# A change to a kernel

A Trainium2 kernel in raw Bass. Each change is traced through the code before it is run; then its result is given, and at the end why.

## The inputs

From the reference program:

~~~python
kernel_name = 'mk_gnn_ffn_d4_gnn_r8_5af5a5'
~~~

The reference program's inputs, by name, type and shape:

~~~text
x: float32 [1250, 512]
src: int32 [20000]
dst: int32 [20000]
edge_attr_4: float32 [20000, 4]
L0_gnn_W: float32 [512, 512]
L0_gnn_b: float32 [512]
L0_ffn_gate_w: float32 [8, 512]
L0_ffn_gate_b: float32 [8]
L0_ffn_w1: float32 [8, 512, 2048]
L0_ffn_b1: float32 [8, 2048]
L0_ffn_w2: float32 [8, 2048, 512]
L0_ffn_b2: float32 [8, 512]
L1_gnn_W: float32 [512, 512]
L1_gnn_W_edge: float32 [4, 512]
L1_gnn_att_src: float32 [4, 128]
L1_gnn_att_dst: float32 [4, 128]
L1_gnn_att_edge: float32 [4, 128]
L1_gnn_bias: float32 [512]
L1_gnn_gamma: float32 [512]
L1_gnn_beta: float32 [512]
L1_ffn_Wr: float32 [512, 8]
L1_ffn_br: float32 [8]
L1_ffn_W1: float32 [8, 512, 256]
L1_ffn_b1: float32 [8, 256]
L1_ffn_W2: float32 [8, 256, 512]
L1_ffn_b2: float32 [8, 512]
L2_gnn_W1: float32 [512, 1024]
L2_gnn_att_src1: float32 [4, 256]
L2_gnn_att_dst1: float32 [4, 256]
L2_gnn_b1: float32 [1024]
L2_gnn_W2: float32 [1024, 1024]
L2_gnn_att_src2: float32 [4, 256]
L2_gnn_att_dst2: float32 [4, 256]
L2_gnn_b2: float32 [1024]
L2_gnn_fcW: float32 [1024, 512]
L2_gnn_fcb: float32 [512]
L2_ffn_gfc1_w: float32 [512, 512]
L2_ffn_gfc1_b: float32 [512]
L2_ffn_gfc2_w: float32 [8, 512]
L2_ffn_gfc2_b: float32 [8]
L2_ffn_W1: float32 [256, 512]
L2_ffn_b1: float32 [256]
L2_ffn_W2: float32 [512, 256]
L2_ffn_b2: float32 [512]
L2_ffn_ln_g: float32 [512]
L2_ffn_ln_b: float32 [512]
L2_ffn_tv_W1: float32 [8, 256, 512]
L2_ffn_tv_b1: float32 [8, 256]
L2_ffn_tv_W2: float32 [8, 512, 256]
L2_ffn_tv_b2: float32 [8, 512]
L2_ffn_tv_ln_g: float32 [8, 512]
L2_ffn_tv_ln_b: float32 [8, 512]
L3_gnn_W_self: float32 [512, 512]
L3_gnn_W_neigh: float32 [512, 512]
L3_gnn_bias: float32 [512]
L3_gnn_gamma: float32 [512]
L3_gnn_beta: float32 [512]
L3_ffn_W_router: float32 [512, 32]
L3_ffn_b_router: float32 [32]
L3_ffn_W_up: float32 [8, 512, 1365]
L3_ffn_b_up: float32 [8, 1365]
L3_ffn_W_down: float32 [32, 1365, 512]
L3_ffn_b_down: float32 [32, 512]
~~~

## The kernel

This version passes the check below. Parts that the changes do not touch are left out, as marked.

~~~python
import math
from contextlib import ExitStack
import concourse.bass as bass
from concourse import mybir
F32 = mybir.dt.float32
BF16 = mybir.dt.bfloat16
F16 = mybir.dt.float16
I32 = mybir.dt.int32
U32 = mybir.dt.uint32
ALU = mybir.AluOpType
ACT = mybir.ActivationFunctionType
AX = mybir.AxisListType.X
ds = bass.ds
N, D, E = 1250, 512, 20000
TP, NT = 125, 10
KC = D // 128
EC = E // TP
BLK, CH = 512, 4
# ... lines 19 to 27 left out
    def up(self, k=1):
        self.count += k
        return self.sem, k
    def at(self, n):
        assert n > 0
        return self.sem, self.base + n
    def now(self):
        return self.sem, self.count
class Env:
    def __init__(self, nc, ctx):
        self.nc, self.ctx, self.sigs, self.k = nc, ctx, {}, 0
    def keep(self, name, shape, dt=F32):
        return self.ctx.enter_context(self.nc.sbuf_tensor(name, shape, dt))
class Stage(ExitStack):
# ... lines 42 to 46 left out
    def sb(self, name, shape, dt=F32):
        return self.enter_context(self.nc.sbuf_tensor(f"{name}_{self.k}", shape, dt))
# ... lines 49 to 57 left out
class Kept:
    def __init__(self, g, ctx):
        self.g, self.nc, self.ctx = g, g.nc, ctx
    def sb(self, name, shape, dt=F32):
        return self.ctx.enter_context(self.nc.sbuf_tensor(f"{name}_kept", shape, dt))
# ... lines 63 to 72 left out
class Chain:
    def __init__(self, eng, sig):
        self.eng, self.sig = eng, sig
    def __call__(self, ins):
        ins.then_inc(*self.sig.up())
        self.eng.wait_ge(*self.sig.now())
        return self.sig.count
def keep_clock(g, out, times):
    for _ in range(times):
        g.nc.tensor.matmul(out, g.identb[:], g.identb[:, None, :].to_broadcast([128, out.shape[1] // 128, 128]),
# ... lines 83 to 189 left out
def prepare(g, edges, x, src, dst, edge_attr, W_edge, att_edge, W0, b0, gate_w, gate_b):
# ... lines 191 to 196 left out
    g.iota = g.keep("iota_nodes", [128, N], F16)
# ... lines 198 to 200 left out
    g.zeros = g.keep("zeros_bf", [1, 512], BF16)
# ... lines 202 to 205 left out
    g.posi = edges.enter_context(nc.sbuf_tensor("edge_slots", [TP, EC], I32))
    g.PS = g.ctx.enter_context(nc.psum_tensor("psum", [128, 8, 512], F32))
# ... lines 208 to 213 left out
    g.tables = SearchTables(g, kept_on, rt.ne, expert_slots(rt.ne)[1] // 2)
    g.recorded = kept_on.sig("records_scattered")
    g.targets = kept_on.sb("slot_targets", [128, NB * CH])
    with Stage(g) as s:
        CT, C, H = s.sb("CT", [128, NT, N]), s.sb("C", [TP, NT, NW]), s.sb("H", [TP, NT, D])
        room, used = CT[:].rearrange("p k n -> p (k n)"), [0]
        def early(parts, *shape):
            n = math.prod(shape)
            ap = room[0:parts, used[0]:used[0] + n]
# ... lines 223 to 233 left out
        pos, posi, low = s.sb("pos", [TP, EC]), g.posi, s.sb("low", [TP, EC], I32)
# ... lines 235 to 262 left out
        placed, sorted_, made = s.sig("one_placed"), s.sig("ones_sorted"), s.sig("slots_turned")
# ... lines 264 to 271 left out
        def sp_program():
# ... lines 273 to 281 left out
            some = none[0:128 - TP, None, :].to_broadcast([128 - TP, NT, D])
# ... lines 283 to 287 left out
            sp.dma_start(g.XS.rearrange("(j p) d -> p j d", p=128),
                         none[:, None, :].to_broadcast([128, g.SB, D])).then_inc(*blank.up(16))
# ... lines 290 to 307 left out
        def pool_program():
            step = Chain(pool, p)
# ... lines 310 to 319 left out
            pool.iota(blkf[:], [[1, NB]], base=0, channel_multiplier=0,
                      allow_small_or_imprecise_dtypes=True).then_inc(*p.up())
            pool.iota(g.iota[:], [[1, N]], base=0, channel_multiplier=0,
                      allow_small_or_imprecise_dtypes=True).then_inc(*p.up())
            pool.iota(g.iota_tp[:], [[1, TP]], base=0, channel_multiplier=0,
                      allow_small_or_imprecise_dtypes=True).then_inc(*p.up())
            pool.iota(g.pcol[:], [[1, 1]], base=0, channel_multiplier=1,
                      allow_small_or_imprecise_dtypes=True).then_inc(*p.up())
            pool.memset(g.zeros[:], 0.0).then_inc(*p.up())
# ... lines 329 to 412 left out
        def dve_positions():
            step = Chain(dve, v)
# ... lines 415 to 418 left out
            for b in range(NT + 1):
                dve.tensor_scalar(ge[:, b, :], dstf[:], float(TP * b), None, ALU.is_ge).then_inc(*v.up())
# ... lines 421 to 429 left out
            dve.nop().then_inc(*counts.up())
            step(dve.tensor_reduce(pos[:], ge[:, 1:NT, :].rearrange("p b c -> p c b"), AX, ALU.add))
            dve.scalar_tensor_tensor(E8[:, :, 1], pos[:], -float(TP), dstf[:], ALU.mult, ALU.add).then_inc(*v.up())
            dve.wait_ge(*p.at(READY))
            dve.wait_ge(*summed.at(1))
            step(dve.tensor_scalar(tot[:], g.PS[0:TP, 5, 0:NT], 1.0, float(BLK - 1), ALU.max, ALU.add))
# ... lines 436 to 440 left out
            step(dve.scalar_tensor_tensor(off[:], off[:], float(BLK), g.PS[0:TP, 4, 0:NT], ALU.mult, ALU.add))
            step(dve.tensor_scalar(off[:], off[:], -1.0, None, ALU.add))
            step(dve.tensor_tensor(off[:, 1:NT], off[:, 1:NT], cum[:, 0:NT - 1, EC - 1], ALU.subtract))
            step(dve.tensor_tensor(cum, cum, off[:, :, None].to_broadcast([TP, NT, EC]), ALU.add))
            step(dve.tensor_tensor(cum, cum, oh, ALU.mult))
            step(dve.tensor_reduce(pos[:], cum.rearrange("p b c -> p c b"), AX, ALU.add))
            step(dve.tensor_copy(posi[:], pos[:]))
# ... lines 448 to 452 left out
            step(dve.scalar_tensor_tensor(pos[:], lowf[:], float(NB * CH), hif[:], ALU.mult, ALU.add))
            step(dve.tensor_copy(posi[:], pos[:]))
            step(dve.tensor_scalar(dnext[:], E8[:, :, 1], 1.0, None, ALU.add))
        def dve_edge_terms():
            step = Chain(dve, v)
# ... lines 458 to 463 left out
            dve.nop().then_inc(*counts.up())
            dve.wait_ge(*summed.at(2))
            step(dve.tensor_scalar(mean[:], g.PS[0:TP, 6, 0:4], 1.0 / E, None, ALU.mult))
        def dve_edge_vectors():
            step = Chain(dve, v)
            dve.wait_ge(*consts.at(48))
            step(dve.tensor_tensor(we, we, att[:, None, :].to_broadcast([128, 4, D]), ALU.mult))
            step(dve.tensor_reduce(g.V[:], we.rearrange("p k (h c) -> p (k h) c", h=4), AX, ALU.add))
            step(dve.tensor_tensor(prod[:], g.V[0:TP, :].rearrange("p (k h) -> p k h", h=4),
                                   mean[:, :, None].to_broadcast([TP, 4, 4]), ALU.mult))
            step(dve.tensor_reduce(g.ae_mean[:], prod[:].rearrange("p k h -> p h k"), AX, ALU.add))
        def dve_onehots(j):
# ... lines 476 to 478 left out
            dve.tensor_tensor(Dh[u][:], g.iota_tp[:, None, :].to_broadcast([128, CH, TP]),
                              order[:, 1, j * CH:(j + 1) * CH, None].to_broadcast([128, CH, TP]),
                              ALU.is_equal).then_inc(*target_hot.up())
            for c in range(CH):
                dve.tensor_scalar(Sh[u][:, c, 0:N], g.iota[:], order[:, 0, j * CH + c:j * CH + c + 1], None,
                                  ALU.is_equal).then_inc(*one.up())
        def dve_counts():
            step = Chain(dve, v)
# ... lines 487 to 506 left out
            for n in range(NT):
                if n >= 2:
                    dve.wait_ge(*sm[n % 2].at(32 * (n // 2)))
                dve.tensor_scalar(mask[n % 2][:], C[:, n, 0:N], 0.0, NEG, ALU.is_equal, ALU.mult).then_inc(*mk.up())
        def dve_place(i):
# ... lines 512 to 514 left out
            dve.tensor_tensor(L[u], g.iota[0:TP, None, 0:128].to_broadcast([TP, BATCH, 128]),
                              lowf[:, cols, None].to_broadcast([TP, BATCH, 128]), ALU.is_equal).then_inc(*placed.up())
            for c in range(BATCH):
                n = BATCH * i + c
                dve.tensor_scalar(R[u][:, c, 0, :], g.iota[0:TP, 0:NB * CH], hif[:, n:n + 1], E8[:, n, 0:1], ALU.is_equal,
                                  ALU.mult).then_inc(*placed.up())
                dve.tensor_scalar(R[u][:, c, 1, :], g.iota[0:TP, 0:NB * CH], hif[:, n:n + 1], dnext[:, n:n + 1],
                                  ALU.is_equal, ALU.mult).then_inc(*placed.up())
        def dve_sort():
# ... lines 524 to 532 left out
            dve.tensor_copy(order[:, 0, :], slots[:, 0, :]).then_inc(*made.up())
            dve.tensor_scalar(order[:, 1, :], slots[:, 1, :], -1.0, None, ALU.add).then_inc(*made.up())
            dve.wait_ge(*made.at(2))
            dve.tensor_copy(g.srcidx[:], order[:, 0, :]).then_inc(*made.up())
            dve.tensor_copy(g.targets[:], order[:, 1, :]).then_inc(*made.up())
        def dve_program():
# ... lines 539 to 544 left out
            dve.wait_ge(*made.at(3))
# ... lines 546 to 553 left out
        def dve_tile(t):
            step, n, one = Chain(dve, v), rt.norm, slice(t, t + 1)
# ... lines 556 to 574 left out
        def act_program():
# ... lines 576 to 585 left out
            act.wait_ge(*made.at(2))
# ... lines 587 to 609 left out
class Router:
    def __init__(self, g, s, W_ap, b_ap, ne, rooms=None, loaded="router_loaded", **norm):
        self.g, self.s, self.ne, self.W_ap, self.b_ap = g, s, ne, W_ap, b_ap
# ... lines 613 to 616 left out
        self.at = list(range(NT))
# ... lines 618 to 620 left out
        self.chosen, self.listed = s.sig("slots_chosen"), s.sig("slots_turned")
# ... lines 622 to 654 left out
    def dve_softmax(self, beside=None):
        dve, step, L, m = self.g.nc.vector, Chain(self.g.nc.vector, self.v), self.L, self.m
        full = [TP, NT, self.ne]
        step(dve.tensor_reduce(m[:], L[:], AX, ALU.max))
        dve.tensor_tensor(L[:], L[:], m[:, :, None].to_broadcast(full), ALU.subtract).then_inc(*self.shifted.up())
# ... lines 660 to 664 left out
        dve.tensor_tensor(L[:], L[:], m[:, :, None].to_broadcast(full), ALU.mult).then_inc(*self.v.up())
        dve.wait_ge(*self.v.now())
    def slots(self, count, keep, WT=None, choice=None):
        s, ne = self.s, self.ne
        self.count, self.kept = count, keep
        self.at = [2 * (t % (NT // 2)) + t // (NT // 2) for t in range(NT)]
# ... lines 671 to 675 left out
        self.sw, self.si = s.sb("slot_w", [count, ne]), s.sb("slot_i", [count, ne], I32)
    def pe_slots(self):
        pe, g, ne = self.g.nc.tensor, self.g, self.ne
# ... lines 679 to 684 left out
        for k, (first, second) in enumerate(((self.val, self.rval), (self.idf, self.rid))):
            pe.transpose(g.PS[0:self.count, k, 0:ne], first[0:ne, :], g.ident[0:ne, 0:ne])
            ins = pe.transpose(g.PS[0:self.count, 2 + k, 0:ne], second[ne:2 * ne, :],
                               g.ident[ne:2 * ne, ne:2 * ne])
        ins.then_inc(*self.listed.up())
    def dve_slots(self):
        dve, step, g, ne, v = self.g.nc.vector, Chain(self.g.nc.vector, self.v), self.g, self.ne, self.v
        WT, ix, val, idf, n = self.WT, self.ix, self.val, self.idf, self.kept
        dve.nop().then_inc(*self.weights.up())
        dve.wait_ge(*self.turned.at(1))
        dve.tensor_copy(WT[:, 0:4 * TP], g.PS[0:2 * ne, 0, 0:4 * TP]).then_inc(*v.up())
        dve.tensor_copy(WT[:, 4 * TP:5 * TP], g.PS[0:2 * ne, 1, 0:TP]).then_inc(*v.up())
        dve.wait_ge(*v.now())
        for i in range(self.count // 8):
            eight = slice(8 * i, 8 * i + 8)
            step(dve.max(val[:, eight], WT))
            dve.max_index(ix[:, eight], val[:, eight], WT).then_inc(*v.up())
            dve.wait_ge(*v.now())
            if i + 1 < self.count // 8:
                step(dve.match_replace(WT, val[:, eight], WT, -2.0))
        dve.tensor_copy(self.rval[ne:2 * ne, 0:n], val[ne:2 * ne, n - 1::-1]).then_inc(*v.up())
        dve.tensor_copy(self.rval[ne:2 * ne, n:], val[ne:2 * ne, n:]).then_inc(*v.up())
        step(dve.tensor_copy(idf[:], ix[:]))
        dve.tensor_scalar(self.rid[ne:2 * ne, 0:n], idf[ne:2 * ne, n - 1::-1], float(N // 2), None,
                          ALU.add).then_inc(*v.up())
        dve.tensor_scalar(self.rid[ne:2 * ne, n:], idf[ne:2 * ne, n:], float(N // 2), None, ALU.add).then_inc(*v.up())
        dve.wait_ge(*v.now())
        dve.nop().then_inc(*self.chosen.up())
        dve.wait_ge(*self.listed.at(1))
        (v0, v1), (t0, t1) = [[g.PS[0:self.count, k + 2 * h, 0:ne] for h in range(2)] for k in range(2)]
        dve.tensor_copy(self.sw[:], v1).then_inc(*v.up())
        step(dve.tensor_copy(self.diff, t1))
        dve.tensor_tensor(self.ge, v0, self.sw[:], ALU.is_ge).then_inc(*v.up())
        step(dve.tensor_tensor(self.diff, t0, self.diff, ALU.subtract))
        dve.tensor_tensor(self.sw[:], v0, self.sw[:], ALU.max).then_inc(*v.up())
        step(dve.tensor_tensor(self.diff, self.diff, self.ge, ALU.mult))
        dve.tensor_tensor(self.si[:], t1, self.diff, ALU.add).then_inc(*v.up())
        dve.wait_ge(*v.now())
# ... lines 723 to 729 left out
class SearchTables:
    SHIFTS = (26, 22, 18, 14, 10, 6, 2, 0)
    VALUES = 6
    def __init__(self, g, s, ne, half):
        self.g, self.ne, self.half = g, ne, half
# ... lines 735 to 737 left out
        self.steps, self.base = s.sb("lane_steps", [128, len(self.SHIFTS)], I32), s.sb("found_bits", [128, 1], I32)
        self.val, self.spare = s.sb("slot_parts", [TP, NT, ne, self.VALUES], BF16), s.sb("spare_rows", [half, 2])
    def dve_program(self, v):
        dve, g, ne, step = self.g.nc.vector, self.g, self.ne, Chain(self.g.nc.vector, v)
# ... lines 742 to 750 left out
        step(dve.tensor_scalar(self.lane[:, 3:4], self.lane[:, 2:3], 0.0, None, ALU.is_equal))
        for r, shift in enumerate(self.SHIFTS[:-1]):
            dve.tensor_scalar(self.steps[:, r:r + 1], self.lane[:, 1:2], float(1 << shift), None,
                              ALU.mult).then_inc(*v.up())
        dve.tensor_copy(self.steps[:, -1:], self.lane[:, 2:3]).then_inc(*v.up())
        dve.tensor_scalar(self.same[:], g.iota[:, 0:ne, None].to_broadcast([128, ne, 16]), self.lane[:, 0:1], None,
                          ALU.is_equal).then_inc(*v.up())
        dve.tensor_scalar(self.lane[:, 4:5], self.lane[:, 1:2], 0.0, None, ALU.is_equal).then_inc(*v.up())
        for h in range(2):
            dve.tensor_scalar(self.spare[:, h:h + 1], g.pcol[0:self.half, :], float(N + h * self.half), None,
                              ALU.add).then_inc(*v.up())
        for t in range(NT):
            dve.memset(self.val[:, t, :, 0:1], float(t)).then_inc(*v.up())
# ... lines 764 to 770 stand in the diff
        self.WT = weights_room[:, 0:N].rearrange("p (b n) -> p b n", b=5)
        self.junk = weights_room[:, N:N + N // 2].bitcast(BF16)
        t = g.tables
        self.same, self.tri, self.ones, self.lane, self.steps = t.same, t.tri, t.ones, t.lane, t.steps
        self.base, self.val, self.spare, self.next = t.base, t.val, t.spare, s.sb("next_bits", [128, 1], I32)
        self.bits, self.digit = s.sb("threshold", [128, 1], I32), s.sb("digit", [128, 1], I32)
        self.cnt, self.cond = s.sb("reach", [128, 1]), s.sb("enough", [128, 1], BF16)
        self.T, self.need = s.sb("lowest", [TP, ne]), s.sb("ties_kept", [TP, ne])
        self.marks = s.sb("over_and_equal", [TP, 2, NT, ne], BF16)
        self.first = s.sb("not_first_tile", [TP, 2 * ne, NT])
# ... lines 781 to 789 stand in the diff
        self.si, self.sj = s.sb("slot_i", [self.half, 2, ne], I32), s.sb("slot_j", [self.half, 2, ne], I32)
        self.sf = s.sb("slot_f", [self.half, ne, 2])
        self.v = s.sig("dve_steps")
        self.ready, self.turned, self.part_in = s.sig("weights_ready"), s.sig("weights_turned"), s.sig("added")
        self.wide = places_room[0][0:TP, 0:NT * ne * 16].rearrange("p (t e i) -> p t e i", t=NT, i=16)
# ... lines 795 to 798 left out
        self.cleared, self.made, self.filled = s.sig("cleared"), s.sig("onehots"), s.sig("slots_chosen")
    def pe_program(self):
        pe, g, ne, R = self.g.nc.tensor, self.g, self.ne, len(self.SHIFTS)
# ... lines 802 to 809 left out
            pe.wait_ge(*self.enough.at(r + 1))
            pe.matmul(g.PS[:, 5, r:r + 1], self.same[:].rearrange("p e i -> p (e i)"), self.cond[:],
                      start=True, stop=True).then_inc(*self.agreed.up())
        pe.wait_ge(*self.found.at(1))
        pe.transpose(g.PS[0:TP, 6, 0:128], self.base[:].bitcast(F32).to_broadcast([128, TP]),
# ... lines 815 to 832 stand in the diff
        act.activation(self.wide[:, 0:5], self.rt.L[:, 0:5, :, None].to_broadcast([TP, 5, self.ne, 16]),
                       ACT.Copy).then_inc(*self.widened[0].up())
        act.wait_ge(*self.turned.at(1))
        act.activation(self.WT[:, 0:2, :], g.PS[:, 0:2, 0:2 * TP], ACT.Copy).then_inc(*self.part_in.up())
    def dve_search(self):
        dve, g, v, SH = self.g.nc.vector, self.g, self.v, self.SHIFTS
        dve.wait_ge(*self.ready.at(1))
        dve.tensor_copy(self.wide[:, 5:NT], self.rt.L[:, 5:NT, :, None].to_broadcast([TP, 5, self.ne, 16])
# ... lines 841 to 846 left out
        step = Chain(dve, v)
        for r, shift in enumerate(SH):
# ... lines 849 to 851 left out
            dve.tensor_scalar(self.cond[:], self.cnt[:], float(self.keep_), self.lane[:, 3:4] if last else
# ... lines 853 to 857 left out
            step(dve.tensor_scalar(self.digit[:], g.PS[:, 5, r:r + 1], -4.0 if last else -1.0,
                                   0.25 if last else float(1 << shift), ALU.add, ALU.mult))
# ... lines 860 to 862 left out
        dve.nop().then_inc(*self.found.up())
    def dve_parts(self):
        dve, L, step = self.g.nc.vector, self.rt.L, Chain(self.g.nc.vector, self.v)
# ... lines 866 to 870 left out
    def dve_places(self):
        dve, g, ne, L = self.g.nc.vector, self.g, self.ne, self.rt.L
        step, full, flat = Chain(dve, self.v), [TP, NT, self.ne], "p a b -> p (a b)"
        dve.wait_ge(*self.spread.at(1))
        step(dve.tensor_copy(self.T[:], g.PS[0:TP, 6, 0:128].rearrange("p (e i) -> p e i", i=16)[:, :, 0]))
        T = self.T[:, None, :].to_broadcast(full)
        dve.tensor_tensor(self.marks[:, 0], L[:], T, ALU.is_gt).then_inc(*self.v.up())
        step(dve.tensor_tensor(self.marks[:, 1], L[:], T, ALU.is_equal))
        dve.nop().then_inc(*self.marked.up())
# ... lines 880 to 886 left out
        step(dve.tensor_tensor_scan(self.cum[:].rearrange(flat), self.first[:].rearrange(flat),
                                    self.tot[:].rearrange(flat), 0.0, ALU.mult, ALU.add))
        dve.tensor_scalar(self.need[:], cum[:, 0, :, NT - 1], -1.0, float(self.keep_), ALU.mult,
# ... lines 890 to 893 left out
        need = self.need[:, :, None].to_broadcast([TP, ne, NT])
        dve.tensor_tensor(self.pos[:], tot[:, 1], need, ALU.min).then_inc(*self.v.up())
        step(dve.tensor_tensor(self.sel[:], tot[:, 1], need, ALU.is_lt))
        dve.tensor_tensor(self.pos[:], self.pos[:], tot[:, 0], ALU.add).then_inc(*self.v.up())
        step(dve.tensor_tensor(self.sel[:], self.sel[:], equal, ALU.mult))
        step(dve.tensor_tensor(self.sel[:], self.sel[:], over, ALU.add))
        step(dve.scalar_tensor_tensor(self.pos[:], self.pos[:], 1.0, self.sel[:], ALU.add, ALU.mult))
        pos = self.pos[:].rearrange("p e t -> p t e")
        dve.tensor_scalar(self.high[:, 0], pos, float(self.half) + 0.5, None, ALU.is_lt).then_inc(*self.v.up())
        step(dve.tensor_scalar(self.high[:, 1], pos, float(self.half) + 0.5, None, ALU.is_gt))
        for h in range(2):
            dve.tensor_tensor(self.vals[:, :, :, h, :], self.val[:], self.high[:, h, :, :, None].to_broadcast(
                [TP, NT, ne, self.VALUES]), ALU.mult).then_inc(*self.v.up())
# ... lines 907 to 926 stand in the diff
        self.ne = ne
        self.cmp, self.low = s.sb("cmp", [TP, NT, ne, ne]), s.sb("low", [TP, ne, ne])
        self.rank, self.rank2 = s.sb("rank", [TP, NT, ne]), s.sb("rank2", [TP, NT, ne])
    def dve_low(self, dve, step):
        step(dve.memset(self.low[:], 1.0))
        for e in range(self.ne):
            step(dve.memset(self.low[:, e, e:self.ne], 0.0))
    def dve_program(self, dve, step, L):
        ne, cmp, low, rank, rank2 = self.ne, self.cmp, self.low, self.rank, self.rank2
        big = [TP, NT, ne, ne]
        other, own = L[:, :, None, :].to_broadcast(big), L[:, :, :, None].to_broadcast(big)
        step(dve.tensor_tensor(cmp[:], other, own, ALU.is_gt))
        step(dve.tensor_reduce(rank[:], cmp[:], AX, ALU.add))
        step(dve.tensor_tensor(cmp[:], other, own, ALU.is_equal))
        step(dve.tensor_tensor(cmp[:], cmp[:], low[:, None, :, :].to_broadcast(big), ALU.mult))
# ... lines 942 to 982 left out
def ffn0(g, w1, b1, w2, b2, attention_weights):
    nc = g.nc
    dve, pe, act, sp, pool = nc.vector, nc.tensor, nc.scalar, nc.sync, nc.gpsimd
    NE, HID = w1.shape[0], w1.shape[2]
    CAP, SL = expert_slots(NE)
    HS, Q = SL // 2, HID // 512
    with Stage(g) as s:
# ... lines 990 to 999 left out
        search = Search(g, s, rt, SL, CAP, token_room[:].rearrange("p u k d -> p (u k d)"),
# ... lines 1001 to 1006 left out
        listed, gathered = s.sig("slots_listed"), [s.sig(f"gathered{u}") for u in range(2)]
# ... lines 1008 to 1012 left out
        FIRST, PER, TERMS, HOTS = 52, 16, 7, 3
        hot = [s.sb(f"hot{u}", [128, CH, TP]) for u in range(HOTS)]
# ... lines 1015 to 1038 left out
        def pool_gather(e):
            if e >= 2:
                pool.wait_ge(*tr.at(e - 1))
            for k in range(2):
                pool.indirect_dma_start(out=xg[e % 2][:, k, :], out_offset=None, in_=g.XND,
                                        in_offset=bass.IndirectOffsetOnAxis(ap=search.si[:, k, e:e + 1], axis=0)
                                        ).then_inc(*gathered[e % 2].up(16))
        def pool_program():
            store_records(g, EARLY, FIRST)
            pool.wait_ge(*listed.at(1))
# ... lines 1049 to 1054 stand in the diff
                if e + 2 < NE:
                    pool_gather(e + 2)
                store_records(g, min(FIRST + PER * e, EC), min(FIRST + PER * (e + 1), EC))
                if e == TERMS - 1:
                    pool.wait_ge(*recorded.at(16 * EC))
                    pool.dma_start(g.rec[:], g.recd.rearrange("(p c) k -> p c k", p=128)).then_inc(*rec_in.up(16))
                pool.wait_ge(*ev.at(4 * (e + 1)))
                for h in range(2):
                    pool.indirect_dma_start(out=g.YP, out_offset=bass.IndirectOffsetOnAxis(
                        ap=search.sj[:, h, e:e + 1], axis=0), in_=wo[e % 2][:, h, :], in_offset=None,
                        compute_op=ALU.add).then_inc(*scattered.up(16))
                pool.wait_ge(*scattered.at(32 * (e + 1)))
                pool.nop().then_inc(*over.up())
# ... lines 1068 to 1087 left out
        def pe_program():
            pe.wait_ge(*biases.at(32))
            pe.transpose(g.PS[:, 7, 0:128], b1r[:], g.ident[:]).then_inc(*b1s.up())
            search.pe_program()
            pe_tokens(0)
            for e in range(NE):
                pe_clear(e)
# ... lines 1095 to 1100 stand in the diff
                    if k == 2 and e + 1 < NE:
                        pe_tokens(e + 1)
                pe_down(e, Q - 1)
            pe_rows(NE - 1)
        def pe_tokens(e):
            u = e % 2
            pe.wait_ge(*gathered[u].at(32 * (e // 2 + 1)))
            if e == 0:
                pe.wait_ge(*listed.at(1))
            elif e >= 2:
# ... lines 1111 to 1116 stand in the diff
                                       xg[u][:, k, c * 128:(c + 1) * 128], g.ident[0:HS, 0:HS])
            ins.then_inc(*tr.up())
        def pe_clear(e):
            pe.wait_ge(*tc.at(e + 1))
            for b in range(2):
                pe.matmul(g.PS[:, 4 + 2 * (e % 2) + b, :], g.zeros[0:1, 0:128], g.zeros[0:1, :], start=True, stop=True)
# ... lines 1123 to 1130 left out
        def act_program():
            act.activation(table_room[:], rt.norm.rs[:], ACT.Exp)
            rt.act_softmax()
            search.act_program()
# ... lines 1135 to 1148 left out
        def dve_edge_terms():
            step = Chain(dve, rt.v)
# ... lines 1151 to 1157 left out
        def act_store_hot(j):
            if j < NB:
                act.wait_ge(*hot_made.at(j + 1))
                act.dma_start(g.DH[j], hot[j % HOTS][:].rearrange("p c n -> p (c n)")
                              ).then_inc(*hot_kept[j % HOTS].up(16))
        def dve_hot(j):
            if j < NB:
                if j >= HOTS:
                    dve.wait_ge(*hot_kept[j % HOTS].at(16 * (j // HOTS)))
                dve.tensor_tensor(hot[j % HOTS][:], g.iota_tp[:, None, :].to_broadcast([128, CH, TP]),
                                  g.targets[:, j * CH:(j + 1) * CH, None].to_broadcast([128, CH, TP]),
                                  ALU.is_equal).then_inc(*hot_made.up())
# ... lines 1170 to 1175 left out
        def dve_program():
            step = Chain(dve, rt.v)
            dve.memset(search.first[:], 1.0).then_inc(*rt.v.up())
            dve.wait_ge(*rt.v.now())
            dve.memset(search.first[:, :, 0:1], 0.0).then_inc(*rt.v.up())
            rt.dve_softmax(rk.dve_low)
            rank, L = rk.dve_program(dve, step, rt.L), rt.L
            dve.wait_ge(*b1s.at(1))
            dve.tensor_copy(b1T[:].rearrange("p e m -> p (e m)"), g.PS[:, 7, 0:128]).then_inc(*b1t.up())
            step(dve.tensor_scalar(rank[:], rank[:], 2.0, None, ALU.is_lt))
            step(dve.tensor_tensor(L[:], L[:], rank[:], ALU.mult))
            step(dve.tensor_scalar(rank[:], rank[:], -1.0, None, ALU.add))
# ... lines 1188 to 1196 stand in the diff
                    dve_edge_terms()
                else:
                    for n in range(per_expert):
                        dve_hot(per_expert * e + n)
# ... lines 1201 to 1212 left out
                for h in range(2):
# ... lines 1214 to 1216 left out
                    dve.tensor_scalar(wo[u][:, h, :], wo[u][:, h, :], search.sw[:, h, e:e + 1], None,
# ... lines 1218 to 1223 left out
def selector(g, s, nh, step):
# ... lines 1225 to 1231 left out
    step(dve.tensor_copy(sel[:], one[:].rearrange("r c h -> r (c h)")[:, :, None].to_broadcast([top, n, TP])))
# ... lines 1233 to 1254 left out
def gnn1_tables(g, s, ACC, AM, cst, term_parts, constants_in, W, bias, gamma, beta, NH, DH):
# ... lines 1256 to 1259 left out
    made, own, heads, terms = s.sig("rows_made"), s.sig("row_steps"), s.sig("row_copied"), s.sig("added")
# ... lines 1261 to 1285 left out
    def pe_program():
# ... lines 1287 to 1294 left out
        for t in range(NT):
# ... lines 1296 to 1307 left out
            ins.then_inc(*made.up())
    def act_program():
# ... lines 1310 to 1317 left out
        for t in range(NT):
# ... lines 1319 to 1321 left out
            act.wait_ge(*made.at(t + 1))
# ... lines 1323 to 1327 left out
    def dve_program():
        step = Chain(dve, v)
# ... lines 1330 to 1339 left out
        for t in range(NT):
            u = t % 3
            dve.wait_ge(*made.at(t + 1))
# ... lines 1343 to 1361 left out
        step(dve.tensor_tensor(M, M, g.ae_mean[:, None, :].to_broadcast([TP, NT, NH]), ALU.add))
# ... lines 1363 to 1367 left out
def gnn1_blocks(g, s, ACC, AM, term_parts, NH, DH):
# ... lines 1369 to 1390 left out
    step = Chain(dve, v)
# ... lines 1392 to 1437 left out
    def dve_onehots(j):
# ... lines 1439 to 1441 left out
        dve.tensor_scalar(DT[j % 2][:], drow[j % 3][0:TP], g.pcol[0:TP, :], None, ALU.is_equal).then_inc(*onehot.up())
# ... lines 1443 to 1481 left out
    def dve_program():
        dve.nop().then_inc(*selected.up())
# ... lines 1484 to 1515 left out
    def pe_look_up(j):
# ... lines 1517 to 1520 left out
        for c in range(CH):
            ins = pe.matmul(g.PS[:, 5, c * WIDE:(c + 1) * WIDE], DT[j % 2][:, c * 128:(c + 1) * 128],
                            am(b)[:, None, :].to_broadcast([TP, WIDE // 8, 8]), start=True, stop=True)
# ... lines 1524 to 1535 left out
    def pe_program():
        pe.matmul(g.PS[:, 4, 0:128], g.zeros[0:1, 0:128], g.zeros[0:1, 0:128], start=True, stop=True)
# ... lines 1538 to 1584 left out
def gnn1_batch_norm(g, s, ACC, cst, NH, DH):
# ... lines 1586 to 1596 left out
    def dve_program():
        step = Chain(dve, v)
        step(dve.tensor_scalar(den[:], acc[:, :, DH], 1e-16, None, ALU.add))
        step(dve.reciprocal(den[:], den[:]))
        for t in range(NT):
            h4 = slice(t * NH, (t + 1) * NH)
            dve.tensor_tensor(O[:, t, :].rearrange("p (h c) -> p h c", c=DH), acc[:, h4, 0:DH],
                              den[:, h4, None].to_broadcast([TP, NH, DH]), ALU.mult).then_inc(*out.up())
# ... lines 1605 to 1616 left out
        step(dve.tensor_tensor(O[:], O[:], rstd[:, None, :].to_broadcast(full), ALU.mult))
# ... lines 1618 to 1636 left out
def ffn1(g, Wr, br, W1, b1, W2, b2):
    nc = g.nc
    dve, pe, act, sp, pool = nc.vector, nc.tensor, nc.scalar, nc.sync, nc.gpsimd
    NE, F = W1.shape[0], W1.shape[2]
    FC = F // 128
    SB, YR = g.SB, 6
    with Stage(g) as s:
        XT, XN = s.sb("XT", [128, KC, N]), s.sb("XN", [TP, NT, D])
# ... lines 1645 to 1648 left out
        before, cum = s.sb("before", [TP, NE, NT]), s.sb("cum", [TP, NE, NT])
        later, tot = s.sb("later_tile", [TP, NE, NT]), s.sb("tot", [TP, NE])
        toti, nblk, cblk = s.sb("toti", [TP, NE], I32), s.sb("nblk", [TP, NE]), s.sb("cblk", [TP, NE])
        off, pos, posi = s.sb("off", [TP, NE]), s.sb("pos", [TP, NT]), s.sb("posi", [TP, NT], I32)
# ... lines 1653 to 1665 left out
        up, up_in, ht, relu = s.sig("up_done"), s.sig("bias_added"), s.sig("turned"), s.sig("activated")
# ... lines 1667 to 1690 left out
        def pool_program():
            step = Chain(pool, p)
# ... lines 1693 to 1697 left out
            pool.iota(blkf[:], [[1, SB]], base=0, channel_multiplier=0,
# ... lines 1699 to 1783 left out
        def dve_places():
            step = Chain(dve, rt.v)
# ... lines 1786 to 1788 left out
            dve.nop().then_inc(*chosen.up())
# ... lines 1790 to 1806 left out
            step(dve.scalar_tensor_tensor(cum[:], off[:, :, None].to_broadcast([TP, NE, NT]), 128.0, cum[:],
                                          ALU.mult, ALU.add))
            step(dve.tensor_tensor(cum[:], cum[:], mask[:].rearrange("p t e -> p e t"), ALU.mult))
            step(dve.tensor_reduce(pos[:], cum[:].rearrange("p e t -> p t e"), AX, ALU.add))
            step(dve.tensor_copy(posi[:], pos[:]))
            dve.nop().then_inc(*placed.up())
# ... lines 1813 to 1816 left out
            dve.nop().then_inc(*experts.up())
# ... lines 1818 to 1834 left out
        def dve_program():
            rt.dve_logits(lambda: rk.dve_low(dve, Chain(dve, rt.v)))
# ... lines 1837 to 1854 left out
def gnn2(g, W1, b1, W2, b2, fcW, fcb):
# ... lines 1856 to 1859 left out
    PS = g.PS
# ... lines 1861 to 1864 left out
    with Stage(g) as s:
# ... lines 1866 to 1868 left out
        ct, psum, RD = [MKF[:, u, :] for u in range(3)], MKF[0:TP, 3, :], MKF[:, 4, :]
# ... lines 1870 to 1891 left out
        mm, half, raw, sm = s.sig("mm"), s.sig("half_done"), s.sig("raw_copied"), s.sig("summed")
# ... lines 1893 to 2036 left out
        def pe_attention(l):
            pe.wait_ge(*hh.at(2 * NT * (l + 1)))
            for h in range(NH):
# ... lines 2040 to 2042 left out
                for k in range(NT):
                    n = l * HK + h * NT + k
                    pe.wait_ge(*pm.at(n + 1))
                    if k == 0:
# ... lines 2047 to 2051 left out
                        pe.matmul(PS[:, 2, :], g.zeros[0:1, 0:128], g.zeros[0:1, :], start=True, stop=True)
                        pe_piece(n, 0, 2)
                        pe_piece(n, 1, 2).then_inc(*mm.up())
                    else:
# ... lines 2056 to 2059 left out
                        if k == NT - 1:
                            ins.then_inc(*half.up())
# ... lines 2062 to 2132 left out
        def act_raw(i):
            h = i % NH
            for c in range(2):
                act.wait_ge(*(half.at(i + 1) if c == 0 else mm.at(NT * (i + 1))))
# ... lines 2137 to 2148 left out
        def act_attention(l):
            first, end = l * HK, (l + 1) * HK
            for n in range(first, end):
                h, k = divmod(n - first, NT)
                if n > first:
                    act_exp(n)
                if n + 2 < end:
                    act_lin(n + 2)
                if l == 0 and n == first + 2:
# ... lines 2158 to 2176 left out
        def dve_max(l):
            step = Chain(dve, v)
# ... lines 2179 to 2182 left out
            for h in range(NH):
# ... lines 2184 to 2199 left out
                dve.nop().then_inc(*ab.up())
# ... lines 2201 to 2234 left out
        def dve_attention(l):
            first, end = l * HK, (l + 1) * HK
            if l:
                dve_first_largest(l)
                dve_weights(first)
            for n in range(first, end):
                h, k = divmod(n - first, NT)
                if n + 1 < end:
# ... lines 2243 to 2245 left out
                if n > first:
# ... lines 2247 to 2253 left out
        def dve_program():
# ... lines 2255 to 2264 left out
            dve.tensor_tensor(g.X[:], g.X[:], fb[:, None, :].to_broadcast([TP, NT, D]), ALU.add).then_inc(*fb_in.up())
# ... lines 2266 to 2276 left out
def ffn2(g, ahead, gfc1, gfc1_b, gfc2, gfc2_b, W1, b1, W2, b2, ln_g, ln_b, tW1, tb1, tW2, tb2, tg, tb):
    nc = g.nc
    dve, pe, act, sp, pool = nc.vector, nc.tensor, nc.scalar, nc.sync, nc.gpsimd
    NE, F = tb1.shape
# ... lines 2281 to 2283 left out
    with Stage(g) as s:
        XT, XN = s.sb("XT", [128, KC, N]), s.sb("XN", [TP + 1, NT, D])
# ... lines 2286 to 2303 left out
        up, relu = s.sig("up_done"), s.sig("activated")
# ... lines 2305 to 2309 left out
        def sp_program():
# ... lines 2311 to 2335 left out
            sp.dma_start(XN[TP:TP + 1, :, :], b2m[:, None, :].to_broadcast([1, NT, D])).then_inc(*b2_in.up(16))
# ... lines 2337 to 2408 left out
        def pool_program():
# ... lines 2410 to 2418 left out
            pool.tensor_tensor(g.X[:], g.X[:], lnb[:, None, :].to_broadcast(full), ALU.add).then_inc(*lnb_in.up())
        def dve_norm_vectors():
            step = Chain(dve, v)
# ... lines 2422 to 2426 left out
        def dve_merge():
            step = Chain(dve, v)
# ... lines 2429 to 2438 left out
            for f in range(FC):
# ... lines 2440 to 2444 left out
                dve.nop().then_inc(*w1_in.up())
# ... lines 2446 to 2448 left out
            dve.nop().then_inc(*w2_in.up())
        def dve_tile(t):
            step = Chain(dve, v)
# ... lines 2452 to 2478 left out
def last_layers(g, out, rooms, ahead, gW, Wr, br, Wu, bu, Wd, bd):
# ... lines 2480 to 2483 left out
    (Wd, Wd_last), NE, F = Wd, bd.shape[0], bu.shape[1]
    NG = bu.shape[0]
    GS = NE // NG
    K = N // NE
    SL = -(-K // 8) * 8
    FM, FR = -(-F // 128), F % 128
    SG = GS * K
# ... lines 2491 to 2495 left out
    with Stage(g) as s:
        XN_all = s.sb("XN", [128, NT, D])
        XN = XN_all[0:TP]
# ... lines 2499 to 2501 left out
        def view(room, parts, at, *shape):
            ap = room[0:parts, at:at + math.prod(shape)]
            return ap.rearrange("p (a b) -> p a b", b=shape[-1])
        ct = [view(flat[i], 128, 0, NT, (t1 - t0) * TP) for i, (t0, t1) in enumerate(GROUPS)]
        S = view(flat[3], TP, 0, NT, D)
        H = view(WU[1][:].rearrange("p a b -> p (a b)"), TP, 0, NT, D)
        xT = [[view(flat[2], 128, NT * 2 * TP + (2 * n + u) * KC * TP, KC, TP) for u in range(2)] for n in range(2)]
        old, spare = g.rec[:].rearrange("p a b -> p (a b)"), g.iota[:].bitcast(F32)
# ... lines 2510 to 2518 left out
        first = Norm(g, s, xn=[XN[:, u, :] for u in range(2)], xT=xT[0])
# ... lines 2520 to 2523 left out
        buT, buL = spare[:, nw + nl + NE:nw + nl + NE + nb], s.sb("buL", [FR, NG])
        rt = Router(g, s, Wr.rearrange("(c p) e -> p c e", p=128), br, NE, dram=g.XND, by="pool", XN=XN, xT=xT[1],
                    tag="_last", names=("rows_squared", "scaled", "rows_centred", "turned", "row_copied", "rows_out"),
                    rooms=(view(spare, 128, 0, KC, NE), spare[0:TP, nw + nl:nw + nl + NE],
                           view(spare, TP, nw, NT, NE)))
        rt.slots(SL, K, old[0:2 * NE, 0:N // 2], [g.iota_tp[0:SL, k * NE:(k + 1) * NE] for k in range(2)])
        norm = rt.norm
        xg, end = XN[0:K, 0:GS, :], XN_all[:, 2 * GS:, :].rearrange("p a d -> p (a d)")
        xgT = view(end, 128, 0, KC, SG)
        half = view(XN_all[:, GS:2 * GS, :].rearrange("p a d -> p (a d)"), 128, 0, FM, SG)
        hT = [[half[:, m, :] for m in range(FM)], [old[:, m * SG:(m + 1) * SG] for m in range(FM - 1)] +
              [end[:, KC * SG:(KC + 1) * SG]]]
        wo = g.X[0:K, 0:2 * GS, :]
        listed, gathered = s.sig("slots_listed"), s.sig("gathered0")
# ... lines 2538 to 2559 left out
        def sp_program():
# ... lines 2561 to 2570 left out
            sp.wait_ge(*first.used.at(NT))
# ... lines 2572 to 2600 left out
        def pe_linear(k, u, xT):
# ... lines 2602 to 2609 left out
            ins.then_inc(*first.used.up())
# ... lines 2611 to 2638 left out
        def dve_take(k, u):
            dve.wait_ge(*first.used.at(k + 1))
# ... lines 2641 to 2646 left out
        def dve_tile(t):
            step = Chain(dve, first.v)
# ... lines 2649 to 2670 left out
        def pool_gather(i):
            if i:
                pool.wait_ge(*tr.at(i))
            for k in range(GS):
                e = GS * i + k
                pool.indirect_dma_start(out=xg[:, k, :], out_offset=None, in_=g.XND,
                                        in_offset=bass.IndirectOffsetOnAxis(ap=rt.si[0:K, e:e + 1], axis=0)
                                        ).then_inc(*gathered.up(16))
        def pool_program():
            pool.wait_ge(*vectors.at(48))
            pool.wait_ge(*first.normed.at(NT))
            pool.tensor_tensor(g.X[:], g.X[:], cst[0:TP, 2:3, :].to_broadcast(full), ALU.add).then_inc(*beta_in.up())
            rt.norm.store(pool)
            pool.wait_ge(*listed.at(1))
# ... lines 2685 to 2701 left out
        def pe_tokens(i):
# ... lines 2703 to 2705 left out
            else:
                pe.wait_ge(*listed.at(1))
# ... lines 2708 to 2785 left out
        def dve_program():
# ... lines 2787 to 2808 left out
            dve.nop().then_inc(*listed.up())
# ... lines 2810 to 2842 left out
def program(nc, A, out):
    with ExitStack() as ctx:
# ... lines 2845 to 2877 left out
        room = between.enter_context(nc.sbuf_tensor("wd_ahead", [128, last_fm, D], F32))
# ... lines 2879 to 2881 left out
        last_layers(g, out, room, [to for to, src in ahead], [A["L3_gnn_" + n] for n in ("bias", "gamma", "beta")],
                    *[A["L3_ffn_" + n] for n in ("W_router", "b_router", "W_up", "b_up")],
                    (A["L3_ffn_W_down"], A["L3_ffn_W_down_last"]), A["L3_ffn_b_down"])
# ... lines 2885 to 2931 left out
~~~

## The check

Each version is built for the chip and then run in the instruction-level simulator with its race detector on. The run must end, and the outputs must be finite and agree with the reference within bounds. A version can fail by a data race, a semaphore race, a deadlock, NaN or inf, wrong values, a read of memory that it has not written, or a refusal by the build. The simulator fills memory that was never written with NaN and refuses most reads of bytes that still belong to an earlier tile.

## Change 1, to the kernel above

~~~diff
--- before.py
+++ after.py
@@ -764,7 +764,7 @@
         dve.memset(self.val[:, :, :, 2:3], 1.0).then_inc(*v.up())
         step(dve.tensor_copy(self.val[:, :, :, 1], g.pcol[0:TP, 0:1, None].to_broadcast([TP, NT, ne])))
 class Search:
-    SHIFTS, VALUES = SearchTables.SHIFTS, SearchTables.VALUES
+    SHIFTS, VALUES, SOON = SearchTables.SHIFTS, SearchTables.VALUES, 6
     def __init__(self, g, s, rt, count, keep, weights_room, places_room):
         self.g, self.rt, self.ne, self.keep_, self.half = g, rt, rt.ne, keep, count // 2
         ne, R = rt.ne, len(self.SHIFTS)
@@ -781,9 +781,10 @@
         self.tot, self.cum = s.sb("tile_sums", [TP, 2 * ne, NT]), s.sb("sums_before", [TP, 2 * ne, NT])
         self.pos, self.sel = s.sb("place", [TP, ne, NT]), s.sb("has_slot", [TP, ne, NT])
         self.high = s.sb("in_second_half", [TP, 2, NT, ne], BF16)
-        size = ne * self.half
-        self.hot = [room[0:TP, 0:NT // 4 * size + size // 2].bitcast(BF16)[:, t * size:(t + 1) * size].rearrange(
-            "p (e n) -> p e n", e=ne) for room in places_room for t in range(NT // 2)]
+        size = NT * self.half
+        spaces = [room[0:TP, 0:2 * size].bitcast(BF16)[:, k * size:(k + 1) * size].rearrange("p (t n) -> p t n", t=NT)
+                  for room in places_room for k in range(4)]
+        self.hot = [spaces[e] if e < self.SOON else spaces[e - self.SOON] for e in range(ne)]
         self.rest = s.sb("weight_rest", [TP, NT, ne])
         self.vals = s.sb("slot_parts_by_half", [TP, NT, ne, 2, self.VALUES], BF16)
         self.sw = s.sb("slot_w", [self.half, 2, ne])
@@ -815,18 +816,22 @@
                      g.ident[:]).then_inc(*self.spread.up())
         pe.matmul(g.PS[0:self.half, 7, :], g.zeros[0:1, 0:self.half], g.zeros[0:1, :], start=True, stop=True)
         pe.wait_ge(*self.marked.at(1))
+        pe.matmul(g.PS[0:self.half, 6, 0:2 * self.VALUES], g.zeros[0:1, 0:self.half], g.zeros[0:1, 0:2 * self.VALUES],
+                  start=True, stop=True)
         marks = self.marks[:].rearrange("p x t e -> p (x t e)")
         pe.matmul(g.PS[0:TP, 0, 0:2 * NT * ne], self.tri[:], marks, start=True, stop=True)
         pe.matmul(g.PS[0:TP, 1, 0:2 * NT * ne], self.ones[:], marks, start=True,
                   stop=True).then_inc(*self.summed.up())
-        width = 2 * self.VALUES
-        for t in range(NT):
-            pe.wait_ge(*self.made.at(t + 1))
-            for e in range(ne):
-                ins = pe.matmul(g.PS[0:self.half, 7, e * width:(e + 1) * width], self.hot[t][:, e, :],
+        self.pe_fill(0, self.SOON)
+    def pe_fill(self, first, end):
+        pe, g, width = self.g.nc.tensor, self.g, 2 * self.VALUES
+        for e in range(first, end):
+            pe.wait_ge(*self.made.at(e + 1))
+            for t in range(NT):
+                ins = pe.matmul(g.PS[0:self.half, 7 if e else 6, e * width:(e + 1) * width], self.hot[e][:, t, :],
                                 self.vals[:, t, e, :, :].rearrange("p h k -> p (h k)"), start=False, stop=True,
                                 skip_group_check=True)
-        ins.then_inc(*self.filled.up())
+            ins.then_inc(*self.filled.up())
     def act_program(self):
         act, g = self.g.nc.scalar, self.g
         act.wait_ge(*self.ready.at(1))
@@ -907,20 +912,25 @@
         step(dve.scalar_tensor_tensor(self.pos[:], self.high[:, 1].rearrange("p t e -> p e t"), -float(self.half),
                                       self.pos[:], ALU.mult, ALU.add))
         step(dve.tensor_scalar(self.pos[:], self.pos[:], -1.0, None, ALU.add))
-        room = [TP, ne, self.half]
-        for t in range(NT):
-            dve.tensor_tensor(self.hot[t][:], g.iota[0:TP, None, 0:self.half].to_broadcast(room),
-                              self.pos[:, :, t:t + 1].to_broadcast(room), ALU.is_equal).then_inc(*self.made.up())
-        dve.wait_ge(*self.filled.at(1))
-        got = g.PS[0:self.half, 7, 0:2 * ne * self.VALUES].rearrange("p (e h k) -> p e h k", h=2, k=self.VALUES)
-        si, sj, sw = [a[:].rearrange("p h e -> p e h") for a in (self.si, self.sj, self.sw)]
-        dve.tensor_scalar(self.sf[:], got[:, :, :, 2], -1.0, 1.0, ALU.mult, ALU.add).then_inc(*self.v.up())
+    def dve_hot(self, e):
+        dve, g, room = self.g.nc.vector, self.g, [TP, NT, self.half]
+        if e >= self.SOON:
+            dve.wait_ge(*self.filled.at(e - self.SOON + 1))
+        dve.tensor_tensor(self.hot[e], g.iota[0:TP, None, 0:self.half].to_broadcast(room),
+                          self.pos[:, e, :, None].to_broadcast(room), ALU.is_equal).then_inc(*self.made.up())
+    def dve_slots(self, e0, e1):
+        dve, g, ne, step = self.g.nc.vector, self.g, self.ne, Chain(self.g.nc.vector, self.v)
+        dve.wait_ge(*self.filled.at(e1))
+        got = g.PS[0:self.half, 7 if e0 else 6, 0:2 * ne * self.VALUES].rearrange("p (e h k) -> p e h k", h=2, k=self.VALUES)
+        got, sf = got[:, e0:e1], self.sf[:, e0:e1]
+        si, sj, sw = [a[:].rearrange("p h e -> p e h")[:, e0:e1] for a in (self.si, self.sj, self.sw)]
+        dve.tensor_scalar(sf, got[:, :, :, 2], -1.0, 1.0, ALU.mult, ALU.add).then_inc(*self.v.up())
         step(dve.tensor_copy(sw, got[:, :, :, 3]))
-        step(dve.tensor_tensor(self.sf[:], self.sf[:], self.spare[:, None, :].to_broadcast([self.half, ne, 2]), ALU.mult))
+        step(dve.tensor_tensor(sf, sf, self.spare[:, None, :].to_broadcast([self.half, e1 - e0, 2]), ALU.mult))
         dve.tensor_tensor(sw, sw, got[:, :, :, 4], ALU.add).then_inc(*self.v.up())
-        step(dve.scalar_tensor_tensor(self.sf[:], got[:, :, :, 0], float(TP), self.sf[:], ALU.mult, ALU.add))
+        step(dve.scalar_tensor_tensor(sf, got[:, :, :, 0], float(TP), sf, ALU.mult, ALU.add))
         dve.tensor_tensor(sw, sw, got[:, :, :, 5], ALU.add).then_inc(*self.v.up())
-        step(dve.tensor_tensor(sj, self.sf[:], got[:, :, :, 1], ALU.add))
+        step(dve.tensor_tensor(sj, sf, got[:, :, :, 1], ALU.add))
         step(dve.tensor_scalar(si, sj, float(N - 1), None, ALU.min))
 class Ranks:
     def __init__(self, s, ne):
@@ -1049,6 +1059,7 @@
             for u in range(2):
                 pool.wait_ge(*rt.norm.stored[u].now())
             pool_gather(0)
+            pool.wait_ge(*listed.at(2))
             pool_gather(1)
             pool.wait_ge(*kept.at(32))
             for e in range(NE):
@@ -1095,6 +1106,8 @@
                 pe_up(e, 0)
                 if e:
                     pe_rows(e - 1)
+                else:
+                    search.pe_fill(search.SOON, NE)
                 for k in range(1, Q):
                     pe_up(e, k)
                     pe_down(e, k - 1)
@@ -1111,6 +1124,7 @@
                 pe.wait_ge(*ev.at(4 * (e - 1)))
             else:
                 pe.wait_ge(*b1t.at(1))
+                pe.wait_ge(*listed.at(2))
             for c in range(KC):
                 for k in range(2):
                     ins = pe.transpose(g.PS[:, 4 + 2 * u + c // 2, (c % 2) * SL + k * HS:(c % 2) * SL + (k + 1) * HS],
@@ -1188,9 +1202,18 @@
             dve.tensor_tensor(L[:], L[:], rank[:], ALU.add).then_inc(*search.ready.up())
             search.dve_search()
             search.dve_places()
+            search.dve_hot(0)
+            search.dve_hot(1)
+            search.dve_slots(0, 1)
             dve.nop().then_inc(*listed.up())
+            for e in range(2, search.SOON):
+                search.dve_hot(e)
             dve.wait_ge(*biases.at(32))
             dve_tokens(0)
+            for e in range(search.SOON, NE):
+                search.dve_hot(e)
+            search.dve_slots(1, NE)
+            dve.nop().then_inc(*listed.up())
             for e in range(NE):
                 u = e % 2
                 if e == TERMS:
~~~

### Trace

1. Hunks in order.
 - `Search` gains `SOON = 6`.
 - `self.hot` becomes one tile per expert, `[TP, NT, half]` bf16, carved from the two rooms of `places_room`.
 - `pe_program` gains a zeroing matmul into bank 6. The fill moves to `pe_fill(first, end)`, which waits `made` and increments `filled` once per expert.
 - On DVE the one-hots become `dve_hot(e)`, and slot decoding becomes `dve_slots(e0, e1)`.
 - Pool waits `listed.at(2)` before `pool_gather(1)`.
 - PE runs `pe_fill(6, NE)` after `pe_up(0, 0)`.
 - `pe_tokens(1)` waits `listed.at(2)`.
 - The DVE program is reordered and increments `listed` twice.

2. Shapes. `b1T` comes from a 128-column transpose, and the lanes are `ne*16` = 128, so NE = 8. PSUM columns `(c % 2) * SL + ...` in a 512-wide bank bound SL by 256, so half is at most 128. At half = 128 the old room slice was `NT//4*size + size//2` = 2*1024 + 512 = 2560 fp32. The new one is 2*10*128 = 2560. In general both are 20*half, so the rooms do not grow. Each room gives four bf16 spaces of 1280 elements: 4*1280*2 = 10240 bytes = 2560 fp32. The indices fit.

3. One-hot operands. `self.pos[:, e, :, None]` is [TP, NT, 1] broadcast to [TP, NT, half], and iota is broadcast over NT. The matmul takes `self.hot[e][:, t, :]` as [TP, half] and `vals[:, t, e]` as [TP, 12]. The output [half, 12] lands at columns 12e. Old and new compute the same sum over t.

4. Reuse of spaces. Experts 0..5 use spaces 0..5. Expert 6 uses space 0 and expert 7 uses space 1. Could `dve_hot(6)` overwrite data still being read? It waits `filled.at(1)`, set by the last of ten matmuls of expert 0. The Trainium skill's tensor engine page says matmuls complete in program order, so all ten have read. `dve_hot(7)` waits `filled.at(2)`. Both are closed.

5. Accumulation in bank 7. The zero matmul with `start=True` covers all 512 columns on 0:half and sets the bits. Experts 1..7 add at columns 12..95. Between fill(0,6) and fill(6,8) PE issues `pe_tokens(0)` into banks 4 and 5 (`4 + 2*u + c//2`), `pe_clear(0)` into 4 and 5, and `pe_up(0, 0)`, whose banks are left out. Printed lines put bank 6/7 work only at odd e, so no visible start=True hits bank 7 in between.

6. Accumulation in bank 6. It held the `spread` transpose, which DVE reads into `self.T` with a completed `step` before `marked`. The new zero matmul follows `pe.wait_ge(*self.marked.at(1))`, so the read is over. It covers columns 0:12, exactly what expert 0 adds to. Its clear spans the whole bank, but nothing else is live there.

7. Bank conflicts. Does `dve_slots(0, 1)` read a bank that PE writes? It reads bank 6 once `filled` is 1, while PE continues with experts 1..5 in bank 7 (`7 if e else 6`). The engines are in different banks. `dve_slots(1, 8)` waits `filled.at(8)`, after every bank 7 write. The next PE writes there are `pe_tokens(1)` in banks 6 and 7, and it now waits `listed.at(2)`. That nop comes after the final `step`, whose wait covers every earlier increment of `v`. Closed on both sides.

8. Slot decoding by slice. `got[:, e0:e1]`, `sf`, `si`, `sj` and `sw` all index e in the same dimension. `sf` is written, then the next `step` (copy to `sw`) waits for the full count before `sf` is read. The addition of column 4 is unwaited by itself but is covered by the following `step`. The broadcast `[half, e1 - e0, 2]` has length 1, then 7. Correct.

9. Pool. `pool_gather(0)` reads `si[:, k, 0:1]` after `listed.at(1)`, written by `dve_slots(0, 1)`. `pool_gather(1)` reads column 1 after `listed.at(2)`, and all later gathers and the `sj` scatters come behind it. The later DVE write covers columns 1..7 only. `dve_tokens(0)` also stands before it, though its waits are left out.

10. Deadlock.
 - DVE hot 0, 1; PE fills 0, 1; DVE decodes and signals `listed` = 1; DVE hot 2..5 need nothing; PE finishes fill(0, 6).
 - Pool has `listed.at(1)` and gathers 0, then waits for 2. PE turns tokens 0 and DVE copies them, giving `tc` (by printed names); PE clears and runs `pe_up(0, 0)`.
 - DVE hot 6 needs `filled` 1 and hot 7 needs `filled` 2, both long since met. PE fills 6, 7, `filled` = 8; DVE decodes and `listed` = 2.
 - PE asks for `listed.at(2)` only at k == 2 of e = 0, after its fill. Nothing in this chain needs Pool beyond gather 0. No cycle.

11. Semaphores. `made` is raised by DVE only, `filled` by PE only and `listed` by DVE only. Each wait is a count of ordered increments, and the final values are 8, 8 and 2.

12. Who else owns the rooms? The old fill was complete before `pe_tokens(0)`. Now spaces 0 and 1 of the first room are live until after `pe_up(0, 0)`. If `places_room[0]` were overwritten by token copies or by the first activation output, this would race. The lines naming the rooms are left out. Printed facts: later one-hots go back to the first room rather than to unused spaces 6 and 7, so the second room is finished before `pe_tokens(0)`. Any writer triggered by a PE instruction later than `pe_fill(6, NE)` remains ordered. No printed line shows a writer in the gap, so this stays open but without evidence of failure.

13. Weighing. Counts, banks, shapes and progress hold. The riskiest visible access is `pe_tokens(1)` writing banks 6 and 7 against the DVE decode, closed by `pe.wait_ge(*listed.at(2))`. The remaining risk is a data race on the room of step 12. The forecast is that the version will pass.

Verdict before the run: it passes the check (chance of passing: 76 in 100).

### Result

The version passed the check. It also gave the right result on a Trainium2 chip.

## Why change 1 passed

A near version failed with a data race:

~~~text
PsumBankConflict: PSUM bank conflict (core 0): PE WRITE(psum) and the earlier DVE READ(psum) both use PSUM bank 7, partitions 0-31, and nothing orders them: the earlier instruction is DVE instruction #940 and engine PE is only synchronized with DVE instructions through #938.
Prior Instruction I-7755 : DVE TensorCopy out=[dt.float32@slot_w_2_set:[[16, 96], [8, 2]]] in=[dt.float32@psum_set+3587:[[4096, 96], [6, 2]]]  update:S[dve_steps]++1
[cut]
~~~

From that version to this one:

~~~diff
--- before.py
+++ after.py
@@ -817,4 +817,6 @@
         pe.matmul(g.PS[0:self.half, 7, :], g.zeros[0:1, 0:self.half], g.zeros[0:1, :], start=True, stop=True)
         pe.wait_ge(*self.marked.at(1))
+        pe.matmul(g.PS[0:self.half, 6, 0:2 * self.VALUES], g.zeros[0:1, 0:self.half], g.zeros[0:1, 0:2 * self.VALUES],
+                  start=True, stop=True)
         marks = self.marks[:].rearrange("p x t e -> p (x t e)")
         pe.matmul(g.PS[0:TP, 0, 0:2 * NT * ne], self.tri[:], marks, start=True, stop=True)
@@ -827,5 +829,5 @@
             pe.wait_ge(*self.made.at(e + 1))
             for t in range(NT):
-                ins = pe.matmul(g.PS[0:self.half, 7, e * width:(e + 1) * width], self.hot[e][:, t, :],
+                ins = pe.matmul(g.PS[0:self.half, 7 if e else 6, e * width:(e + 1) * width], self.hot[e][:, t, :],
                                 self.vals[:, t, e, :, :].rearrange("p h k -> p (h k)"), start=False, stop=True,
                                 skip_group_check=True)
@@ -920,5 +922,5 @@
         dve, g, ne, step = self.g.nc.vector, self.g, self.ne, Chain(self.g.nc.vector, self.v)
         dve.wait_ge(*self.filled.at(e1))
-        got = g.PS[0:self.half, 7, 0:2 * ne * self.VALUES].rearrange("p (e h k) -> p e h k", h=2, k=self.VALUES)
+        got = g.PS[0:self.half, 7 if e0 else 6, 0:2 * ne * self.VALUES].rearrange("p (e h k) -> p e h k", h=2, k=self.VALUES)
         got, sf = got[:, e0:e1], self.sf[:, e0:e1]
         si, sj, sw = [a[:].rearrange("p h e -> p e h")[:, e0:e1] for a in (self.si, self.sj, self.sw)]
~~~

The easiest place to break is the early decode. `search.dve_slots(0, 1)` reads expert 0's sums after `filled.at(1)`, while PE goes on with `self.pe_fill(0, self.SOON)`, which at expert 1 waits only for `made`.

In the near version all experts shared bank 7. The message names DVE's read at `psum_set+3587` on 96 partitions. As 7*512 = 3584, that is column 3 of bank 7, the operand `got[:, :, :, 3]` copied into `sw` for expert 0. PE was synchronized with DVE only through #938 and the read is #940. The writing PE instruction is not printed; it is likely an expert 1 fill matmul, which needs only `made.at(2)`. The columns differ, but the bank and partitions 0-31 are the same. The Trainium skill's PSUM page gives the rule: two engines must be kept apart by bank and 32-partition quadrant, not by address.

The passing version puts expert 0 in bank 6 through `7 if e else 6`, and reads it through `7 if e0 else 6`. The added bank 6 matmul with `start=True` zeroes columns 0:12 after `marked.at(1)`, so `start=False` adds onto zeros, and DVE has already read the old transpose there. The second decode of bank 7 waits for `filled.at(8)`, and `pe_tokens(1)`, which writes banks 6 and 7, waits for `listed.at(2)`.

The trace in hindsight. The forecast was right. Step 7 decided it: DVE reads bank 6 while PE fills experts 1..5 in bank 7, and the waits on `filled.at(8)` and `listed.at(2)` order the second decode against the fills before it and `pe_tokens(1)` after it. Step 6 covers the zeroing. 

Step 5 rested on left-out banks of `pe_up`, step 7 on those of `pe_up` and `pe_down` when it called `pe_tokens(1)` the next PE write to bank 7, step 10 on the left-out waits around `tc`, and step 12 on unseen room owners. Step 12 also did not ask about `pool_gather(0)`, which now starts after `listed.at(1)` while later one-hots are still being made. The pass shows no conflict for these in the simulated run, and the chip run gave the right result; the printed lines alone do not close them. The actual half is 96, within step 2's bound of 128.

To carry over. When a PSUM result is split so that one engine reads the first part while PE still fills the rest, check that the two parts lie in different banks (or quadrants), not just different columns, and that a new bank is zeroed after its last reader.
